# A change to a kernel

A Trainium2 kernel in Tile for eight cores. Each change is traced through the code before it is run; then its result is given, and at the end why.

## The inputs

From the reference program:

~~~python
kernel_name = 'mk_seq_preln_d2_jaxref_r4_9c5523'
~~~

The reference program's inputs, by name, type and shape, before any split over the cores:

~~~text
L0_attn_x: bfloat16 [16, 512, 256]
L0_attn_Wq: bfloat16 [256, 256]
L0_attn_bq: bfloat16 [256]
L0_attn_Wk: bfloat16 [256, 256]
L0_attn_bk: bfloat16 [256]
L0_attn_Wv: bfloat16 [256, 256]
L0_attn_bv: bfloat16 [256]
L0_attn_Wo: bfloat16 [256, 256]
L0_attn_bo: bfloat16 [256]
L0_ffn_W_r: bfloat16 [256, 256]
L0_ffn_W_k: bfloat16 [256, 256]
L0_ffn_W_v: bfloat16 [256, 256]
L0_ffn_mu_r: bfloat16 [256]
L0_ffn_mu_k: bfloat16 [256]
L1_attn_q_w: bfloat16 [256, 256]
L1_attn_k_w: bfloat16 [256, 256]
L1_attn_v_w: bfloat16 [256, 256]
L1_attn_o_w: bfloat16 [256, 256]
L1_ffn_wf: bfloat16 [256, 256]
L1_ffn_uf: bfloat16 [256, 256]
L1_ffn_bf: bfloat16 [256]
L1_ffn_wi: bfloat16 [256, 256]
L1_ffn_ui: bfloat16 [256, 256]
L1_ffn_bi: bfloat16 [256]
L1_ffn_wc: bfloat16 [256, 256]
L1_ffn_uc: bfloat16 [256, 256]
L1_ffn_bc: bfloat16 [256]
L1_ffn_wo: bfloat16 [256, 256]
L1_ffn_uo: bfloat16 [256, 256]
L1_ffn_bo: bfloat16 [256]
L1_ffn_in_c: bfloat16 [256]
~~~

## The kernel

This version passes the check below. Parts that the changes do not touch are left out, as marked.

~~~python
import ml_dtypes
import numpy as np
import concourse.bass as bass
from concourse import mybir
from concourse.libnrt import ArmIdentity
from concourse.replica_groups import get_dma_mask_from_physical
BF = mybir.dt.bfloat16
F32 = mybir.dt.float32
ACT = mybir.ActivationFunctionType
OP = mybir.AluOpType
EPS = 1e-5
GROUPS = [list(range(8))]
EXP_SHIFT = -40.0
REC_LO = 1e-30
REC_HI = 1e25
WARM = 26
def input_shard_spec():
    return {}
def _constants():
    bf = ml_dtypes.bfloat16
    ident = np.eye(128, dtype=np.float32)
    p = np.arange(128)[:, None]
# ... lines 23 to 48 left out
def kernel(tc, ins, outs):
    nc = tc.nc
    out = outs[0]
    V, S, G, T, SY = nc.vector, nc.scalar, nc.gpsimd, nc.tensor, nc.sync
    from contextlib import ExitStack
    with ExitStack() as outer:
        cp = outer.enter_context(tc.sbuf_pool(name="const", bufs=1))
        es = outer.enter_context(ExitStack())
        x2pool = es.enter_context(tc.sbuf_pool(name="x2pool", bufs=1))
        recs = cp.tile([128, 16, 16], F32, name="recs")
        flags = cp.tile([128, 8], F32, name="flags")
        V.memset(flags[:], 256.0)
        done = [0]
        wp = es.enter_context(tc.sbuf_pool(name="work", bufs=2))
        pp = es.enter_context(tc.sbuf_pool(name="pt", bufs=5))
        kmp = es.enter_context(tc.sbuf_pool(name="km", bufs=3))
        early = ExitStack()
        psS = es.enter_context(tc.psum_pool(name="psS", bufs=2))
        psV = es.enter_context(tc.psum_pool(name="psV", bufs=2))
        psM = es.enter_context(tc.psum_pool(name="psM", bufs=2))
        ep = early.enter_context(tc.sbuf_pool(name="early", bufs=1))
        def mm(o, l, r, start, stop):
            T.matmul(o, lhsT=l, rhs=r, start=start, stop=stop, skip_group_check=True)
        def in_order(insts):
            for a, b in zip(insts, insts[1:]):
                tc.add_manual_dep(b.ins, a.ins.name, mybir.DependencyInfo(mybir.DependencyClass.NoSync, mybir.DependencyReason.DATA))
# ... lines 75 to 77 left out
        pid = SY.partition_id()
        xin = {}
        x = ins["L0_attn_x"]
        def load_x(w):
            t = ep.tile([128, 1024], BF, name=f"x_{w}")
            src = x[bass.ds(pid + 8 * w, 1), :, :].rearrange("o (p q) c -> p (o q c)", q=4)
            SY.dma_start(out=t[:], in_=src)
            xin[w] = t[:].rearrange("p (q c) -> p q c", q=4)
        def load_w(name, eng):
            t = (cp if name in ("L1_attn_v_w", "L1_attn_o_w") else ep).tile([128, 2, 256], BF, name="w_" + name)
            eng.dma_start(out=t[:], in_=ins[name][:, :].rearrange("(k p) o -> p k o", p=128))
            return t
        csm = cp.tile([128, 140], BF, name="csm")
        load_x(0)
        S.dma_start(out=csm[:], in_=small_d[:, :])
        ident, m16, m32 = csm[:, 0:128], csm[:, 128:136], csm[:, 136:140]
        warm = cp.tile([128, 512], BF, name="warm")
        V.memset(warm[:], 0.0)
        wps = psS.tile([128, 2, 512], F32, name="s")
        for i in range(WARM):
            mm(wps[:, 0, :], warm[:, 0:128], warm[:], i == 0, i == WARM - 1)
        rows = cp.tile([128, 256], BF, name="rows")
        V.memset(rows[:], 0.0)
        ROW = ["L0_attn_bo", "L0_attn_bq", "L0_attn_bk", "L0_attn_bv", "L0_ffn_mu_r", "L0_ffn_mu_k", "L1_ffn_in_c",
               "L1_ffn_bo", "L1_ffn_bf", "L1_ffn_bi", "L1_ffn_bc"]
        def load_row(i, eng):
            eng.dma_start(out=rows[i:i + 1, :], in_=ins[ROW[i]][:].unsqueeze(0))
        wk0 = load_w("L0_attn_Wk", S)
        wq0 = load_w("L0_attn_Wq", SY)
        for i in (2, 1, 3, 4, 5):
            load_row(i, S)
        for i in (0, 6, 7, 8, 9, 10):
            load_row(i, G)
        wv0 = load_w("L0_attn_Wv", SY)
        wo0 = load_w("L0_attn_Wo", SY)
        nat = {}
# ... lines 114 to 116 left out
        wq1p = cp.tile([128, 2, 16, 32], BF, name="wq1p")
        wk1p = cp.tile([128, 2, 16, 32], BF, name="wk1p")
        for t, n in ((wq1p, "q_w"), (wk1p, "k_w")):
            G.memset(t[:], 0.0)
            for k in range(2):
                SY.dma_start(out=t[:, k, :, 0:16], in_=ins["L1_attn_" + n][k * 128:(k + 1) * 128, :].rearrange("p (h d) -> p h d", d=16))
        v1, o1 = [load_w("L1_attn_" + n, SY) for n in ("v_w", "o_w")]
        cbig = cp.tile([128, 2560], BF, name="cbig_sb")
        SY.dma_start(out=cbig[:], in_=big_d[:, :])
        cQ = cbig[:, 0:2048].rearrange("p (g n) -> p g n", g=4)
        cK = cbig[:, 2048:2560]
        for n in ("wf", "uf", "wi", "ui", "wc", "uc", "wo", "uo"):
            nat["L1_ffn_" + n] = load_w("L1_ffn_" + n, SY)
        crow = cp.tile([128, 256], BF, name="crow")
        V.memset(crow[:], 0.0)
        psR = psM.tile([128, 2, 16], BF, name="m")
        for k in range(2):
            T.transpose(out=psR[:, k, :], in_=rows[0:16, k * 128:(k + 1) * 128], identity=csm[0:16, 0:16])
        cols = cp.tile([128, 2, 16], F32, name="cols")
        S.activation(out=cols[:], in_=psR[:], func=ACT.Copy)
        colsb = cp.tile([128, 2, 16], BF, name="colsb")
        S.activation(out=colsb[:], in_=psR[:], func=ACT.Copy)
        mskf = cp.tile([128, 12], F32, name="mskf")
        V.tensor_copy(out=mskf[:], in_=csm[:, 128:140])
        def col(i, k):
            return cols[:, k, i:i + 1]
        sel = cp.tile([128, 5, 128], BF, name="sel")
        for j, (i, sc) in enumerate(((0, 1.0), (7, 1.0), (9, 0.5), (8, 0.5), (10, 1.0))):
            V.tensor_scalar(out=sel[:, j, :], in0=ident[:, i:i + 1].to_broadcast([128, 128]), scalar1=sc, scalar2=None, op0=OP.mult)
        e0 = sel[:, 0, :]
        mhalf = cp.tile([128, 4], F32, name="mhalf")
        G.memset(mhalf[:], -0.5)
        vaug = []
        for i in range(2):
            t = cp.tile([128, 4, 16, 17], BF, name=f"vaug{i}")
            G.memset(t[:, :, :, 16:17], 1.0)
            vaug.append(t)
        def layernorm(src, name, tight=False):
            xn = wp.tile([128, 4, 256], BF, name="xn")
            st = wp.tile([128, 4, 6], F32, name="st")
            mv = wp.tile([128, 4, 2], F32, name="mv")
            rs = wp.tile([128, 4], F32, name="rs")
            ve = wp.tile([128, 4], F32, name="ve")
            seq = []
            for q in (0, 2):
                for i in (q, q + 1):
                    seq.append(V.bn_stats(out=st[:, i, :], in_=src[:, i, :]))
                for i in (q, q + 1):
                    seq.append(V.bn_aggr(out=mv[:, i, :], in_=st[:, i, :]))
                seq.append(V.tensor_scalar(out=ve[:, q:q + 2], in0=mv[:, q:q + 2, 1], scalar1=EPS, scalar2=None, op0=OP.add))
                G.tensor_tensor(out=rs[:, q:q + 2], in0=ve[:, q:q + 2], in1=mhalf[:, 0:2], op=OP.pow)
            for q in range(4):
                seq.append(V.tensor_scalar(out=xn[:, q, :], in0=src[:, q, :], scalar1=mv[:, q, 0:1], scalar2=rs[:, q:q + 1],
                                           op0=OP.subtract, op1=OP.mult))
            if tight:
                in_order(seq)
            return xn
        def transpose_in(xn, wide=False):
            ps = psS.tile([128, 2, 1024], BF, name="s") if wide else psM.tile([128, 2, 512], BF, name="m")
            for q in range(4):
                for k in range(2):
                    T.transpose(out=ps[:, k, q * 128:(q + 1) * 128], in_=xn[:, q, k * 128:(k + 1) * 128], identity=ident)
            return ps
        def feat_plain(xn, wide=False):
            ps = transpose_in(xn, wide)
            t = wp.tile([128, 2, 512], BF, name="xnT")
            V.tensor_copy(out=t[:, 0, :], in_=ps[:, 0, 0:512])
            S.activation(out=t[:, 1, :], in_=ps[:, 1, 0:512], func=ACT.Copy)
            return t
        def feat_natural(xn):
            ps = transpose_in(xn)
            t = wp.tile([128, 2, 512], BF, name="xnT")
            V.tensor_copy(out=t[:].rearrange("p k (t q) -> p k q t", q=4), in_=ps[:].rearrange("p k (q t) -> p k q t", q=4))
            return t
        fbuf = []
        for i in range(2):
            t = cp.tile([128, 2, 514], BF, name=f"fbuf{i}")
            G.memset(t[:, :, 384:386], 0.0)
            fbuf.append(t)
        def feat_ffn(xn, w):
            ps = transpose_in(xn)
            t = fbuf[w]
            V.tensor_copy(out=t[:, :, 0:384], in_=ps[:, :, 0:384])
            V.tensor_copy(out=t[:, :, 386:514], in_=ps[:, :, 384:512])
            return t
        def make_v(xnT, wv, w):
            va = vaug[w]
            for half in range(2):
                ps = psM.tile([128, 2, 256], F32, name="m")
                for a in range(2):
                    kt = half * 2 + a
                    for k in range(2):
                        mm(ps[:, a, :], xnT[:, k, kt * 128:(kt + 1) * 128], wv[:, k, :], a == 0 and k == 0, a == 1 and k == 1)
                yield
                S.activation(out=va[:, half * 2:half * 2 + 2, :, 0:16], in_=ps[:].rearrange("p a (h d) -> p a h d", d=16), func=ACT.Copy)
                yield
        def qkv0(xnT, w):
            qT = ep.tile([128, 2, 512], BF, name=f"qT0_{w}")
            kT = ep.tile([128, 2, 512], BF, name=f"kT0_{w}")
            for g in range(2):
                ps = psM.tile([128, 512], F32, name="m")
                for k in range(2):
                    mm(ps[:], wk0[:, k, g * 128:(g + 1) * 128], xnT[:, k, :], k == 0, k == 1)
                V.tensor_scalar(out=kT[:, g, :], in0=ps[:], scalar1=col(2, g), scalar2=0.25, op0=OP.add, op1=OP.mult)
                ps = psM.tile([128, 512], F32, name="m")
                for k in range(2):
                    mm(ps[:], wq0[:, k, g * 128:(g + 1) * 128], xnT[:, k, :], k == 0, k == 1)
                if w == 0:
                    S.activation(out=qT[:, g, :], in_=ps[:], func=ACT.Identity, bias=col(1, g), scale=1.0)
                else:
                    V.tensor_scalar(out=qT[:, g, :], in0=ps[:], scalar1=col(1, g), scalar2=None, op0=OP.add)
                yield
            yield from make_v(xnT, wv0, w)
            groups = []
            for g in range(2):
                for half in range(2):
                    heads = [(8 * g + 4 * half + r, kT[:, g, :], qT[:, g, :], mskf[:, 4 * half + r:4 * half + r + 1]) for r in range(4)]
                    groups.append((heads, 4 * (2 * g + half)))
            g0[w] = groups
        def qkv1(xnT, w):
            qT = wp.tile([128, 4, 512], BF, name="qT1")
            kT = wp.tile([128, 4, 512], BF, name="kT1")
            for g in range(4):
                ps = psM.tile([128, 512], F32, name="m")
                for k in range(2):
                    mm(ps[:], T_["wk"][:, k, g * 4:(g + 1) * 4, :].rearrange("p h d -> p (h d)"), xnT[:, k, :], k == 0, k == 1)
                V.scalar_tensor_tensor(out=kT[:, g, :], in0=ps[:], scalar=0.25, in1=cK, op0=OP.mult, op1=OP.add)
                ps = psM.tile([128, 512], F32, name="m")
                for k in range(2):
                    mm(ps[:], T_["wq"][:, k, g * 4:(g + 1) * 4, :].rearrange("p h d -> p (h d)"), xnT[:, k, :], k == 0, k == 1)
                V.tensor_tensor(out=qT[:, g, :], in0=ps[:], in1=cQ[:, g, :], op=OP.add)
                yield
            yield from make_v(xnT, v1, w)
            groups = []
            for g in range(4):
                heads = [(4 * g + r, kT[:, g, :], qT[:, g, :], mskf[:, 8 + r:9 + r]) for r in range(4)]
                groups.append((heads, 4 * g))
            g1[w] = groups
        def half_T(o, oT, k):
            ps = psM.tile([128, 512], BF, name="m")
            for q in range(4):
                T.transpose(out=ps[:, q * 128:(q + 1) * 128], in_=o[:, q, k * 128:(k + 1) * 128], identity=ident)
            V.tensor_copy(out=oT[:, k, :], in_=ps[:])
        def attention(groups, va, causal, res, lead=60):
            o = wp.tile([128, 4, 256], BF, name="o")
            if causal:
                packs = [[(0, 0)], [(1, 0)], [(2, 0), (3, 256)]]
            else:
                packs = [[(kb, 0)] for kb in range(4)]
            oT = wp.tile([128, 2, 512], BF, name="oT")
            for heads, h0 in groups:
                km = kmp.tile([128, 4, 512], BF, name="km")
                for r in range(4):
                    V.tensor_scalar(out=km[:, r, :], in0=heads[r][1], scalar1=heads[r][3], scalar2=None, op0=OP.mult)
                pv = psV.tile([128, 4, 4, 17], F32, name="pv")
                todo = []
                first = [True]
                def flush(n, last):
                    while len(todo) > n:
                        blocks, pt, pair = todo.pop(0)
                        for kb, off in blocks:
                            for r2 in range(2):
                                r = 2 * pair + r2
                                h = heads[r][0]
                                for qt in range(kb if causal else 0, 4):
                                    c = off + (qt - (kb if causal else 0)) * 128
                                    fin = last and not todo and (kb, off) == blocks[-1] and r2 == 1 and qt == 3
                                    mm(pv[:, qt, r, :], pt[:, r2, c:c + 128], va[:, kb, h, :], first[0], fin)
                                    first[0] = False
                for blocks in packs:
                    for pair in range(2):
                        sp = psS.tile([128, 2, 512], F32, name="s")
                        pt = pp.tile([128, 2, 512], BF, name="pt")
                        hp = tc.high_priority(offset=lead)
                        hp.__enter__()
                        for r2 in range(2):
                            h, _, qA, _ = heads[2 * pair + r2]
                            kA = km[:, 2 * pair + r2, :]
                            for i, (kb, off) in enumerate(blocks):
                                q0 = 128 * kb if causal else 0
                                width = 512 - q0
                                mm(sp[:, r2, off:off + width], kA[:, kb * 128:(kb + 1) * 128], qA[:, q0:512],
                                   i == 0, i == len(blocks) - 1)
                        kb, off = blocks[-1]
                        W = off + (512 - 128 * kb if causal else 512)
                        S.activation(out=pt[:, :, 0:W], in_=sp[:, :, 0:W], func=ACT.Exp, bias=EXP_SHIFT, scale=1.0)
                        hp.__exit__(None, None, None)
                        if causal:
                            if len(blocks) == 1:
                                d = pt[:, :, 0:128]
                                pat = [[0, 2], [1, 128]]
                            else:
                                d = pt[:].rearrange("p r (a b) -> p r a b", b=256)[:, :, :, 0:128]
                                pat = [[0, 2], [0, 2], [1, 128]]
                            G.affine_select(out=d, in_=d, pattern=pat, compare_op=OP.is_ge, fill=0.0, base=0, channel_multiplier=-1)
                        todo.append((blocks, pt, pair))
                        flush(2, False)
                        yield
                flush(0, True)
                rec = recs[:, done[0], :].rearrange("p (a b) -> p a b", a=4)
                done[0] += 1
                V.reciprocal(out=rec, in_=pv[:, :, :, 16])
                V.tensor_tensor(out=o[:, :, h0 * 16:h0 * 16 + 64].rearrange("p q (h d) -> p q h d", h=4), in0=pv[:, :, :, 0:16], in1=rec.unsqueeze(3).to_broadcast([128, 4, 4, 16]), op=OP.mult)
                if h0 in (4, 12):
                    half_T(o, oT, h0 // 8)
            res.append(oT)
        def out_proj(oT, wo, natural, xsrc, xdst):
            for half in range(2):
                ps = psM.tile([128, 2, 256], F32, name="m")
                for k in range(2):
                    for a in range(2):
                        q = half * 2 + a
                        l = oT[:, k, :].rearrange("p (t q) -> p q t", q=4)[:, q, :] if natural else oT[:, k, q * 128:(q + 1) * 128]
                        mm(ps[:, a, :], l, wo[:, k, :], a == 0 and k == 0, a == 1 and k == 1)
                V.tensor_tensor(out=xdst[:, half * 2:half * 2 + 2, :], in0=xsrc[:, half * 2:half * 2 + 2, :], in1=ps[:], op=OP.add)
                yield
        def ffn(x1, w):
            xn = layernorm(x1, "f")
            for _ in range(4):
                yield
# ... lines 337 to 339 left out
            ka = wp.tile([128, 2, 512], BF, name="ka")
            for m in range(2):
                ps = psM.tile([128, 512], F32, name="m")
# ... lines 343 to 349 left out
                t = wp.tile([128, 512], BF, name="krelu")
# ... lines 351 to 355 left out
            x2 = x2pool.tile([128, 4, 256], F32, name=f"x2_{w}")
            for half in range(2):
                ps = psM.tile([128, 2, 256], F32, name="m")
# ... lines 359 to 364 left out
                th = wp.tile([128, 2, 256], F32, name="th")
                S.activation(out=th[:], in_=ps[:], func=ACT.Tanh, scale=0.5)
                ps2 = psM.tile([128, 2, 256], F32, name="m")
# ... lines 368 to 371 left out
                u = wp.tile([128, 2, 256], F32, name="u")
# ... lines 373 to 377 left out
        def wtrans(name):
            ps = psM.tile([128, 2, 256], BF, name="m")
            for ic in range(2):
                for oc in range(2):
                    T.transpose(out=ps[:, ic, oc * 128:(oc + 1) * 128], in_=nat[name][:, oc, ic * 128:(ic + 1) * 128], identity=ident)
            return ps
        def wT_scaled(name, scale):
            ps = wtrans(name)
            t = cp.tile([128, 2, 256], BF, name="T_" + name)
            nc.vector.tensor_scalar(out=t[:], in0=ps[:], scalar1=scale, scalar2=None, op0=OP.mult)
            return t
        shift_t = cp.tile([128, 1], F32, name="shift_t")
        G.memset(shift_t[:], EXP_SHIFT)
        g0, g1, x2s, T_ = {}, {}, {}, {}
        omu = cp.tile([128, 2, 2], F32, name="omu")
        S.activation(out=omu[:], in_=cols[:, :, 4:6], func=ACT.Copy, scale=-1.0, bias=1.0)
        mus = {n: (cols[:, :, 4 + i], omu[:, :, i]) for i, n in enumerate("rk")}
        def wT_mu(name, n):
            ps = wtrans(name)
            res = []
            for i in range(2):
                t = cp.tile([128, 2, 256], BF, name=f"T{i}_" + name)
                for k in range(2):
                    V.tensor_scalar(out=t[:, k, :], in0=ps[:, k, :], scalar1=mus[n][i][:, k:k + 1], scalar2=None, op0=OP.mult)
                res.append(t)
            return res
        def prep0():
            ps = psM.tile([1, 256], F32, name="m")
            for k in range(2):
                mm(ps[:], colsb[:, k, 3:4], wo0[:, k, :], k == 0, k == 1)
            V.tensor_tensor(out=crow[0:1, :], in0=ps[:], in1=rows[0:1, :], op=OP.add)
            ps = psM.tile([128, 256], F32, name="m")
            mm(ps[:], e0, crow[:], True, True)
            crb = cp.tile([128, 256], F32, name="crb")
            V.tensor_copy(out=crb[:], in_=ps[:])
            T_["crb"] = crb
            for w in range(2):
                xc = ep.tile([128, 4, 256], F32, name=f"x1_{w}")
                G.tensor_tensor(out=xc[:], in0=xin[w], in1=crb[:].unsqueeze(1).to_broadcast([128, 4, 256]), op=OP.add)
                xcs[w] = xc
            T_["wq"], T_["wk"] = wq1p, wk1p
# ... lines 419 to 422 left out
            T_["v"] = wT_scaled("L0_ffn_W_v", 0.5)
            yield
        xn0 = layernorm(xin[0], "a", tight=True)
        for _ in qkv0(feat_plain(xn0, wide=True), 0):
            pass
        def side1():
            xn1 = layernorm(xin[1], "a")
            yield
            t = feat_plain(xn1)
            yield
            yield from qkv0(t, 1)
            yield from prep0()
            yield from wl_prep()
        WL = {}
        xcs = {}
        def wl_prep():
            for n, sc in (("wf", 0.5), ("uf", 0.25), ("wi", 0.5), ("ui", 0.25), ("wc", 1.0), ("uc", 0.5), ("wo", 1.0), ("uo", 0.5)):
                WL[n] = wT_scaled("L1_ffn_" + n, sc)
                yield
        def post0(o, w):
            x1 = xcs[w]
            yield from out_proj(o, wo0, False, x1, x1)
            yield from ffn(x1, w)
            yield
            xn = layernorm(x2s[w], "b")
            for _ in range(4):
                yield
            xnT = feat_natural(xn)
            yield
            yield
            yield from qkv1(xnT, w)
        def chain(*gens):
            for g in gens:
                yield from g
        def weave(main, side, nside, nmain):
            done = 0
            for i, _ in enumerate(main):
                while done < nside and done * nmain < (i + 1) * nside:
                    if next(side, "end") == "end":
                        done = nside
                        break
                    done += 1
            for _ in side:
                pass
        oA0, oB0, oA1, oB1 = [], [], [], []
        weave(attention(g0[0], vaug[0], False, oA0, 60), side1(), 22, 30)
        weave(attention(g0[1], vaug[1], False, oB0, 60), post0(oA0[0], 0), 33, 30)
        weave(attention(g1[0], vaug[0], True, oA1, 60), post0(oB0[0], 1), 33, 14)
        wl = WL
        WX = [wl[n] for n in ("wi", "wf", "wc")]
        WU = [wl[n] for n in ("ui", "uf", "uc")]
        xr, xr2T = {}, {}
        early.close()
        lp = es.enter_context(tc.sbuf_pool(name="late", bufs=1))
        redo_path = False
        def keep_warm(pool, name, rhs, n):
            ps = pool.tile([128, 512], F32, name=name)
            for i in range(n):
                mm(ps[:], warm[:, 0:128], rhs, i == 0, i == n - 1)
        def fin1(o, w):
            xs = wp.tile([128, 4, 256], BF, name="xs")
            r = cp.tile([128, 1024], BF, name=f"xr_{w}")
            with tc.collective(replica_groups=GROUPS, shared_outs=[r[:]], sems=2) as cc:
                op = out_proj(o, o1, True, x2s[w], xs)
                n = []
                for half in range(2):
                    next(op)
                    hs = slice(half * 512, (half + 1) * 512)
                    n.append(cc.remote_dma_broadcast_einops(r[:, hs], xs[:].rearrange("p q c -> p (q c)")[:, hs], remote_sem=cc.sems[half],
                                                            rearrange="R (S p) f -> S (R p) f", sizes={"S": 8, "p": 16}))
                for half in range(2):
                    cc.wait_inc(cc.sems[half], n[half], acquire=[r[:, half * 512:(half + 1) * 512]])
            if w == 1 and not redo_path:
                keep_warm(psS, "s", xs[:].rearrange("p q c -> p (q c)")[:, 0:512], 7)
            xr[w] = r[:].rearrange("p (q c) -> p q c", q=4)
            yield
        def recv_ln(w):
            xn = layernorm(xr[w], "c", tight=w == 1)
            yield
            ps = transpose_in(xn, wide=w == 1)
            t = x2pool.tile([128, 2, 512], BF, name=f"xr2T_{w}")
            V.tensor_copy(out=t[:, 0, :], in_=ps[:, 0, 0:512])
            if w == 1:
                S.activation(out=t[:, 1, :], in_=ps[:, 1, 0:512], func=ACT.Copy)
            else:
                V.tensor_copy(out=t[:, 1, :], in_=ps[:, 1, :])
            xr2T[w] = t
            yield
        state = []
        def init_state(pool):
            sbf = pool.tile([128, 2, 64], BF, name="sbf_init")
            for k in range(2):
                sth = pool.tile([128, 4, 64], F32, name=f"sth_init{k}")
                S.activation(out=sth[:, 3, :], in_=col(6, k).to_broadcast([128, 64]), func=ACT.Copy, scale=2.0)
                S.activation(out=sbf[:, k, :], in_=col(6, k).to_broadcast([128, 64]), func=ACT.Copy, scale=2.0)
                state.append((sth, sbf[:, k, :]))
        init_state(cp)
        def scan_step(w, tl):
            ps = psM.tile([128, 2, 3, 64], F32, name="m")
            xt = xr2T[w][:].rearrange("p k (q t r) -> p k q t r", q=4, t=8)[:, :, :, tl, :]
            late = w == 1 and tl == 0
            n_mm = [0]
            def acc(o_, l_, r_):
                n_mm[0] += 1
                mm(o_, l_, r_, n_mm[0] == 1, n_mm[0] == 30)
            def x_part():
                for k in range(2):
                    for h in range(2):
                        for m in range(3):
                            acc(ps[:, h, m, :].rearrange("p (q r) -> p q r", q=4), WX[m][:, k, h * 128:(h + 1) * 128], xt[:, k, :, :])
            if not late:
                x_part()
            for h in range(2):
                for m in range(3):
                    acc(ps[:, h, m, :], rows[:, h * 128:(h + 1) * 128], sel[:, 2 + m, 0:64])
            for k in range(2):
                for h in range(2):
                    for m in range(3):
                        acc(ps[:, h, m, :], WU[m][:, k, h * 128:(h + 1) * 128], state[k][1])
            if late:
                x_part()
            last = w == 1 and tl == 7
            if last and not redo_path:
                keep_warm(psM, "m", state[1][1].unsqueeze(1).to_broadcast([128, 8, 64]), 6)
            prod = wp.tile([128, 2, 2, 64], F32, name="prod")
            nb = wp.tile([128, 2, 64], BF, name="nb")
            seq = []
            for h in range(2):
                th = state[h][0]
                S.activation(out=th[:, 0:3, :], in_=ps[:, h, :, :], func=ACT.Tanh)
                seq.append(V.scalar_tensor_tensor(out=prod[:, h, :, :], in0=th[:, 0:2, :], scalar=1.0, in1=th[:, 2:4, :], op0=OP.add, op1=OP.mult))
                if not last:
                    seq.append(V.scalar_tensor_tensor(out=nb[:, h, :], in0=prod[:, h, 1, :], scalar=0.5, in1=prod[:, h, 0, :], op0=OP.mult, op1=OP.add))
            if last:
                V.scalar_tensor_tensor(out=nb[:], in0=prod[:, :, 1, :], scalar=0.5, in1=prod[:, :, 0, :], op0=OP.mult, op1=OP.add)
            for h in range(2):
                nt = None
                if not last:
                    nt = wp.tile([128, 4, 64], F32, name=f"sth{h}{tl % 2}")
                    seq.append(V.scalar_tensor_tensor(out=nt[:, 3, :], in0=prod[:, h, 1, :], scalar=0.5, in1=prod[:, h, 0, :], op0=OP.mult, op1=OP.add))
                state[h] = (nt, nb[:, h, :], nb)
            if w == 1:
                in_order(seq)
        def tailgen(o, w):
            yield from fin1(o, w)
            yield from recv_ln(w)
            for t in range(8):
                scan_step(w, t)
                yield
        weave(attention(g1[1], vaug[1], True, oB1, 60), tailgen(oA1[0], 0), 14, 20)
        for _ in tailgen(oB1[0], 1):
            pass
        ev = [lp.tile([128, 8, 1024], BF, name=f"every{w}") for w in range(2)]
        for w in range(2):
            for r in range(1, 8):
                G.memset(ev[w][:, r, :], 0.0)
        yps = []
        for w in range(2):
            ps = psS.tile([128, 4, 256], F32, name="s")
            for q in range(4):
                for k in range(2):
                    mm(ps[:, q, :], xr2T[w][:, k, q * 128:(q + 1) * 128], wl["wo"][:, k, :], q % 2 == 0 and k == 0, False)
                mm(ps[:, q, :], sel[:, 1, :], rows[:], False, False)
            yps.append(ps)
        zb = cp.tile([128, 2, 4, 8, 16], BF, name="zb")
        zsrc = state[0][2][:].rearrange("p k (q r) -> p k q r", q=4)
        for half in range(2):
            hs = slice(2 * half, 2 * half + 2)
            for k in range(2):
                V.tensor_copy(out=zb[:, k, hs, :, :], in_=zsrc[:, k, hs, :].unsqueeze(2).to_broadcast([128, 2, 8, 16]))
        for w in range(2):
            for half in range(2):
                hs = slice(2 * half, 2 * half + 2)
                for q in (2 * half, 2 * half + 1):
                    for k in range(2):
                        z = zb[:, k, q, :, :].rearrange("p a b -> p (a b)")
                        mm(yps[w][:, q, :], z, wl["uo"][:, k, :], False, q % 2 == 1 and k == 1)
                th = wp.tile([128, 2, 256], BF, name="oth")
                S.activation(out=th[:], in_=yps[w][:, hs, :], func=ACT.Tanh)
                V.tensor_tensor(out=ev[w][:, 0, half * 512:(half + 1) * 512].rearrange("p (q c) -> p q c", q=2), in0=th[:],
                                in1=xr[w][:, hs, :], op=OP.add)
        phys = {a.logical: a for a in (ArmIdentity(k, n=128) for k in range(128))}
        inlo = lp.tile([128, 256], F32, name="inlo")
        inhi = lp.tile([128, 256], F32, name="inhi")
        rv = recs[:].rearrange("p a b -> p (a b)")
        V.tensor_scalar(out=inlo[:], in0=rv, scalar1=REC_LO, scalar2=None, op0=OP.is_ge)
        V.scalar_tensor_tensor(out=inhi[:], in0=rv, scalar=REC_HI, in1=inlo[:], op0=OP.is_le, op1=OP.mult)
        V.tensor_reduce(out=flags[:, 0:1], in_=inhi[:], axis=mybir.AxisListType.X, op=OP.add)
        chunks = [(w, slice(half * 512, (half + 1) * 512)) for w in range(2) for half in range(2)]
        with tc.collective(replica_groups=GROUPS, shared_outs=[ev[0][:, 1:8, :], ev[1][:, 1:8, :], flags[:, 1:8]], sems=5) as cc:
            for arm in tc.SwitchCoreId([mybir.EngineType.Pool], n=128):
# ... lines 614 to 616 left out
                if me:
                    cc.remote_dma(flags[:, me:me + 1], flags[:, 0:1], remote_sem=cc.sems[4], pid=dst.pnc, routing_id=dst.rid,
                                  dma_engine_mask=get_dma_mask_from_physical(arm.pa.phys, dst.phys))
                    for c, (w, cs) in enumerate(chunks):
                        cc.remote_dma(ev[w][:, me, cs], ev[w][:, 0, cs], remote_sem=cc.sems[c], pid=dst.pnc, routing_id=dst.rid,
                                      dma_engine_mask=get_dma_mask_from_physical(arm.pa.phys, dst.phys))
                else:
                    cc.wait_entry_barrier(synchronizes=[ev[0][:, 1:8, :], ev[1][:, 1:8, :], flags[:, 1:8]])
                    n = sum(bin(get_dma_mask_from_physical(phys[base + r].pa.phys, dst.phys)).count("1") for r in range(1, 8))
# ... lines 626 to 629 left out
        def rows_of(w, t, r):
            return out[8 * w + t, :, :].rearrange("(r p q) c -> p r (q c)", r=8, p=16)[:, r, :]
        def own(w, cs, e):
            e.dma_start(out=out[8 * w:8 * w + 8, 0:64, :].rearrange("t (p q) c -> t p (q c)", p=16)[:, :, cs], in_=ev[w][:, 0, cs])
        def theirs(w, cs):
            for t in range(8):
                e = SY if t % 2 == 0 else S
                e.dma_start(out=rows_of(w, t, slice(1, 8))[:, :, cs], in_=ev[w][16 * t:16 * t + 16, 1:8, cs])
# ... lines 638 to 645 left out
        fmin = lp.tile([128, 1], F32, name="fmin")
        good = lp.tile([128, 1], BF, name="good")
        ones = lp.tile([128, 1], BF, name="ones")
        bad = cp.tile([1, 1], mybir.dt.int32, name="bad")
        V.memset(ones[:], 1.0)
        V.tensor_reduce(out=fmin[:], in_=flags[:], axis=mybir.AxisListType.X, op=OP.min)
        V.tensor_scalar(out=good[:], in0=fmin[:], scalar1=255.5, scalar2=None, op0=OP.is_ge)
        ps = psM.tile([1, 1], F32, name="m")
        mm(ps[:], good[:], ones[:], True, True)
        V.tensor_scalar(out=bad[:], in0=ps[:], scalar1=127.5, scalar2=None, op0=OP.is_lt)
        es.close()
        redo = nc.values_load(bad[0:1, 0:1], min_val=0, max_val=1)
        def attention_exact(groups, va, causal, o):
            for heads, h0 in groups:
                km = kmp.tile([128, 4, 512], BF, name="km")
                for r in range(4):
                    V.tensor_scalar(out=km[:, r, :], in0=heads[r][1], scalar1=heads[r][3], scalar2=None, op0=OP.mult)
                for r in range(4):
                    h, _, qA, _ = heads[r]
                    for qt in range(4):
                        nb = qt + 1 if causal else 4
                        n = 128 * nb
                        sp = psS.tile([128, 512], F32, name="sx")
                        mm(sp[:, 0:n], qA[:, qt * 128:(qt + 1) * 128], km[:, r, 0:n], True, True)
                        sc = wp.tile([128, 512], F32, name="sc")
# ... lines 671 to 674 left out
                        mx = wp.tile([128, 1], F32, name="mx")
                        V.tensor_reduce(out=mx[:], in_=sc[:, 0:n], axis=mybir.AxisListType.X, op=OP.max)
                        V.tensor_scalar(out=mx[:], in0=mx[:], scalar1=-1.0, scalar2=None, op0=OP.mult)
                        pq = wp.tile([128, 512], BF, name="pq")
                        S.activation(out=pq[:, 0:n], in_=sc[:, 0:n], func=ACT.Exp, bias=mx[:, 0:1], scale=1.0)
                        tp = psS.tile([128, 4, 128], BF, name="tp")
                        for kb in range(nb):
                            T.transpose(out=tp[:, kb, :], in_=pq[:, kb * 128:(kb + 1) * 128], identity=ident)
                        pT = wp.tile([128, 4, 128], BF, name="pT")
                        V.tensor_copy(out=pT[:, 0:nb, :], in_=tp[:, 0:nb, :])
                        pv = psS.tile([128, 17], F32, name="pvx")
                        for kb in range(nb):
                            mm(pv[:], pT[:, kb, :], va[:, kb, h, :], kb == 0, kb == nb - 1)
                        rc = wp.tile([128, 1], F32, name="rc")
                        V.reciprocal(out=rc[:], in_=pv[:, 16:17])
                        V.tensor_scalar(out=o[:, qt, h * 16:h * 16 + 16], in0=pv[:, 0:16], scalar1=rc[:, 0:1], scalar2=None, op0=OP.mult)
        def drain(gen):
            for _ in gen:
                pass
        x3d = nc.dram_tensor("x3_redo", [16, 512, 256], BF, kind="Internal")
        redo_path = True
        with tc.If(redo != 0), ExitStack() as rs:
# ... lines 697 to 703 left out
            with tc.For_i(0, 16, 1) as b:
                xt_ = ep.tile([128, 4, 256], BF, name="xb")
# ... lines 706 to 708 left out
                x1 = ep.tile([128, 4, 256], F32, name="x1")
                V.tensor_tensor(out=x1[:], in0=xt_[:], in1=T_["crb"][:].unsqueeze(1).to_broadcast([128, 4, 256]), op=OP.add)
                o = wp.tile([128, 4, 256], BF, name="o")
                attention_exact(g0[0], vaug[0], False, o)
                oT = wp.tile([128, 2, 512], BF, name="oT")
# ... lines 714 to 719 left out
                o = wp.tile([128, 4, 256], BF, name="o")
                attention_exact(g1[0], vaug[0], True, o)
                oT = wp.tile([128, 2, 512], BF, name="oT")
                for k in range(2):
                    half_T(o, oT, k)
                xs = wp.tile([128, 4, 256], BF, name="xs")
                drain(out_proj(oT, o1, True, x2s[0], xs))
                SY.dma_start(out=x3d[bass.ds(b, 1), :, :].rearrange("o (p q) c -> p (o q c)", q=4), in_=xs[:].rearrange("p q c -> p (q c)"))
            with tc.For_i(0, 512, 64) as j:
                for w in range(2):
                    xr_ = ep.tile([128, 1024], BF, name=f"xr_redo{w}")
# ... lines 731 to 741 left out
                for w in range(2):
                    fo = ep.tile([128, 1024], BF, name=f"fo_redo{w}")
                    for half in range(2):
                        ps = psM.tile([128, 2, 256], F32, name="m")
# ... lines 746 to 752 left out
                        th = wp.tile([128, 2, 256], BF, name="oth")
# ... lines 754 to 759 left out
~~~

## The check

Each version is built for the chip and then run in the instruction-level simulator with its race detector on. The run must end, and the outputs must be finite and agree with the reference within bounds. A version can fail by a data race, a semaphore race, a deadlock, NaN or inf, wrong values, a read of memory that it has not written, or a refusal by the build. The simulator fills memory that was never written with NaN and refuses most reads of bytes that still belong to an earlier tile. Tile gives a tile its slot at its first write; tiles of one tag take their slots in the order in which the code first writes them, while other ready work may be reordered; a deadlock over slots is found when the kernel is built. The race detector takes semaphore waits and drains, with what follows from them, as order. Queue order serves between TensorE's matmuls and transposes, except in the row-tile case below; on another engine it does not order a compute instruction's write after an earlier compute instruction's read, whatever the distance. It also counts as data races, when nothing orders them, two engines on one PSUM bank and 32-partition quadrant, reads included; two matmuls from different row tiles of one tiling mode into one bank and quadrant; and two Pool instructions in which different Q7 cores both read or both write the same 16 partitions, the cores being counted from each operand's start partition. A wait on an engine's compute instruction covers its earlier compute instructions. Most reads of SBUF or PSUM bytes last written under another tensor's name are refused, padding included.

## Change 1, to the kernel above

~~~diff
--- before.py
+++ after.py
@@ -68,7 +68,7 @@
         psM = es.enter_context(tc.psum_pool(name="psM", bufs=2))
         ep = early.enter_context(tc.sbuf_pool(name="early", bufs=1))
         def mm(o, l, r, start, stop):
-            T.matmul(o, lhsT=l, rhs=r, start=start, stop=stop, skip_group_check=True)
+            return T.matmul(o, lhsT=l, rhs=r, start=start, stop=stop, skip_group_check=True)
         def in_order(insts):
             for a, b in zip(insts, insts[1:]):
                 tc.add_manual_dep(b.ins, a.ins.name, mybir.DependencyInfo(mybir.DependencyClass.NoSync, mybir.DependencyReason.DATA))
@@ -101,13 +101,13 @@
         ROW = ["L0_attn_bo", "L0_attn_bq", "L0_attn_bk", "L0_attn_bv", "L0_ffn_mu_r", "L0_ffn_mu_k", "L1_ffn_in_c",
                "L1_ffn_bo", "L1_ffn_bf", "L1_ffn_bi", "L1_ffn_bc"]
         def load_row(i, eng):
-            eng.dma_start(out=rows[i:i + 1, :], in_=ins[ROW[i]][:].unsqueeze(0))
+            return eng.dma_start(out=rows[i:i + 1, :], in_=ins[ROW[i]][:].unsqueeze(0))
         wk0 = load_w("L0_attn_Wk", S)
         wq0 = load_w("L0_attn_Wq", SY)
-        for i in (2, 1, 3, 4, 5):
+        for i in (2, 1, 4, 5, 3, 0):
             load_row(i, S)
-        for i in (0, 6, 7, 8, 9, 10):
-            load_row(i, G)
+        mhalf = cp.tile([128, 4], F32, name="mhalf")
+        G.memset(mhalf[:], -0.5)
         wv0 = load_w("L0_attn_Wv", SY)
         wo0 = load_w("L0_attn_Wo", SY)
         nat = {}
@@ -129,12 +129,12 @@
             nat["L1_ffn_" + n] = load_w("L1_ffn_" + n, SY)
         crow = cp.tile([128, 256], BF, name="crow")
         V.memset(crow[:], 0.0)
-        psR = psM.tile([128, 2, 16], BF, name="m")
+        psR = psM.tile([128, 2, 6], BF, name="m")
         for k in range(2):
-            T.transpose(out=psR[:, k, :], in_=rows[0:16, k * 128:(k + 1) * 128], identity=csm[0:16, 0:16])
-        cols = cp.tile([128, 2, 16], F32, name="cols")
+            T.transpose(out=psR[:, k, :], in_=rows[0:6, k * 128:(k + 1) * 128], identity=csm[0:6, 0:6])
+        cols = cp.tile([128, 2, 6], F32, name="cols")
         S.activation(out=cols[:], in_=psR[:], func=ACT.Copy)
-        colsb = cp.tile([128, 2, 16], BF, name="colsb")
+        colsb = cp.tile([128, 2, 6], BF, name="colsb")
         S.activation(out=colsb[:], in_=psR[:], func=ACT.Copy)
         mskf = cp.tile([128, 12], F32, name="mskf")
         V.tensor_copy(out=mskf[:], in_=csm[:, 128:140])
@@ -144,14 +144,13 @@
         for j, (i, sc) in enumerate(((0, 1.0), (7, 1.0), (9, 0.5), (8, 0.5), (10, 1.0))):
             V.tensor_scalar(out=sel[:, j, :], in0=ident[:, i:i + 1].to_broadcast([128, 128]), scalar1=sc, scalar2=None, op0=OP.mult)
         e0 = sel[:, 0, :]
-        mhalf = cp.tile([128, 4], F32, name="mhalf")
-        G.memset(mhalf[:], -0.5)
         vaug = []
         for i in range(2):
             t = cp.tile([128, 4, 16, 17], BF, name=f"vaug{i}")
             G.memset(t[:, :, :, 16:17], 1.0)
             vaug.append(t)
-        def layernorm(src, name, tight=False):
+        tight_end, pows = [None], []
+        def layernorm(src, name, tight=False, after=None):
             xn = wp.tile([128, 4, 256], BF, name="xn")
             st = wp.tile([128, 4, 6], F32, name="st")
             mv = wp.tile([128, 4, 2], F32, name="mv")
@@ -164,24 +163,33 @@
                 for i in (q, q + 1):
                     seq.append(V.bn_aggr(out=mv[:, i, :], in_=st[:, i, :]))
                 seq.append(V.tensor_scalar(out=ve[:, q:q + 2], in0=mv[:, q:q + 2, 1], scalar1=EPS, scalar2=None, op0=OP.add))
-                G.tensor_tensor(out=rs[:, q:q + 2], in0=ve[:, q:q + 2], in1=mhalf[:, 0:2], op=OP.pow)
+                p_ = G.tensor_tensor(out=rs[:, q:q + 2], in0=ve[:, q:q + 2], in1=mhalf[:, 0:2], op=OP.pow)
+                pows.append(p_)
             for q in range(4):
                 seq.append(V.tensor_scalar(out=xn[:, q, :], in0=src[:, q, :], scalar1=mv[:, q, 0:1], scalar2=rs[:, q:q + 1],
                                            op0=OP.subtract, op1=OP.mult))
             if tight:
-                in_order(seq)
+                in_order(([after] if after else []) + seq)
+                tight_end[0] = seq[-1]
             return xn
         def transpose_in(xn, wide=False):
-            ps = psS.tile([128, 2, 1024], BF, name="s") if wide else psM.tile([128, 2, 512], BF, name="m")
+            if wide:
+                ps = [psM.tile([128, 512], BF, name="m"), psS.tile([128, 512], BF, name="s")]
+            else:
+                both = psM.tile([128, 2, 512], BF, name="m")
+                ps = [both[:, 0, :], both[:, 1, :]]
             for q in range(4):
                 for k in range(2):
-                    T.transpose(out=ps[:, k, q * 128:(q + 1) * 128], in_=xn[:, q, k * 128:(k + 1) * 128], identity=ident)
-            return ps
+                    T.transpose(out=ps[k][:, q * 128:(q + 1) * 128], in_=xn[:, q, k * 128:(k + 1) * 128], identity=ident)
+            if wide:
+                return [p[:] for p in ps]
+            return both
         def feat_plain(xn, wide=False):
             ps = transpose_in(xn, wide)
             t = wp.tile([128, 2, 512], BF, name="xnT")
-            V.tensor_copy(out=t[:, 0, :], in_=ps[:, 0, 0:512])
-            S.activation(out=t[:, 1, :], in_=ps[:, 1, 0:512], func=ACT.Copy)
+            ps = ps if wide else [ps[:, 0, :], ps[:, 1, :]]
+            V.tensor_copy(out=t[:, 0, :], in_=ps[0])
+            S.activation(out=t[:, 1, :], in_=ps[1], func=ACT.Copy)
             return t
         def feat_natural(xn):
             ps = transpose_in(xn)
@@ -257,6 +265,7 @@
             for q in range(4):
                 T.transpose(out=ps[:, q * 128:(q + 1) * 128], in_=o[:, q, k * 128:(k + 1) * 128], identity=ident)
             V.tensor_copy(out=oT[:, k, :], in_=ps[:])
+        lastpt, exps = [None], []
         def attention(groups, va, causal, res, lead=60):
             o = wp.tile([128, 4, 256], BF, name="o")
             if causal:
@@ -299,8 +308,9 @@
                                    i == 0, i == len(blocks) - 1)
                         kb, off = blocks[-1]
                         W = off + (512 - 128 * kb if causal else 512)
-                        S.activation(out=pt[:, :, 0:W], in_=sp[:, :, 0:W], func=ACT.Exp, bias=EXP_SHIFT, scale=1.0)
+                        e_ = S.activation(out=pt[:, :, 0:W], in_=sp[:, :, 0:W], func=ACT.Exp, bias=EXP_SHIFT, scale=1.0)
                         hp.__exit__(None, None, None)
+                        exps.append(e_)
                         if causal:
                             if len(blocks) == 1:
                                 d = pt[:, :, 0:128]
@@ -310,6 +320,7 @@
                                 pat = [[0, 2], [0, 2], [1, 128]]
                             G.affine_select(out=d, in_=d, pattern=pat, compare_op=OP.is_ge, fill=0.0, base=0, channel_multiplier=-1)
                         todo.append((blocks, pt, pair))
+                        lastpt[0] = pt
                         flush(2, False)
                         yield
                 flush(0, True)
@@ -423,10 +434,13 @@
             T_["v"] = wT_scaled("L0_ffn_W_v", 0.5)
             yield
         xn0 = layernorm(xin[0], "a", tight=True)
+        head_end = tight_end[0]
+        late_rows = [load_row(i, G) for i in (6, 7, 8, 9, 10)]
+        in_order([pows[1], late_rows[0]])
         for _ in qkv0(feat_plain(xn0, wide=True), 0):
             pass
         def side1():
-            xn1 = layernorm(xin[1], "a")
+            xn1 = layernorm(xin[1], "a", tight=True, after=head_end)
             yield
             t = feat_plain(xn1)
             yield
@@ -483,6 +497,8 @@
             xs = wp.tile([128, 4, 256], BF, name="xs")
             r = cp.tile([128, 1024], BF, name=f"xr_{w}")
             with tc.collective(replica_groups=GROUPS, shared_outs=[r[:]], sems=2) as cc:
+                if w == 1 and not redo_path:
+                    keep_warm(psS, "s", lastpt[0][:, 0, :], 3)
                 op = out_proj(o, o1, True, x2s[w], xs)
                 n = []
                 for half in range(2):
@@ -501,22 +517,29 @@
             yield
             ps = transpose_in(xn, wide=w == 1)
             t = x2pool.tile([128, 2, 512], BF, name=f"xr2T_{w}")
-            V.tensor_copy(out=t[:, 0, :], in_=ps[:, 0, 0:512])
+            ps = ps if w == 1 else [ps[:, 0, :], ps[:, 1, :]]
+            V.tensor_copy(out=t[:, 0, :], in_=ps[0])
             if w == 1:
-                S.activation(out=t[:, 1, :], in_=ps[:, 1, 0:512], func=ACT.Copy)
+                S.activation(out=t[:, 1, :], in_=ps[1], func=ACT.Copy)
             else:
-                V.tensor_copy(out=t[:, 1, :], in_=ps[:, 1, :])
+                V.tensor_copy(out=t[:, 1, :], in_=ps[1])
             xr2T[w] = t
             yield
         state = []
         def init_state(pool):
+            ps = psM.tile([128, 2, 16], BF, name="m")
+            for k in range(2):
+                T.transpose(out=ps[:, k, :], in_=rows[0:16, k * 128:(k + 1) * 128], identity=csm[0:16, 0:16])
+            inc = pool.tile([128, 2], F32, name="inc")
+            V.tensor_copy(out=inc[:], in_=ps[:, :, 6])
             sbf = pool.tile([128, 2, 64], BF, name="sbf_init")
             for k in range(2):
                 sth = pool.tile([128, 4, 64], F32, name=f"sth_init{k}")
-                S.activation(out=sth[:, 3, :], in_=col(6, k).to_broadcast([128, 64]), func=ACT.Copy, scale=2.0)
-                S.activation(out=sbf[:, k, :], in_=col(6, k).to_broadcast([128, 64]), func=ACT.Copy, scale=2.0)
+                for o_ in (sth[:, 3, :], sbf[:, k, :]):
+                    V.tensor_scalar(out=o_, in0=inc[:, k:k + 1].to_broadcast([128, 64]), scalar1=2.0, scalar2=None, op0=OP.mult)
                 state.append((sth, sbf[:, k, :]))
         init_state(cp)
+        lastmm, newest = {}, [None]
         def scan_step(w, tl):
             ps = psM.tile([128, 2, 3, 64], F32, name="m")
             xt = xr2T[w][:].rearrange("p k (q t r) -> p k q t r", q=4, t=8)[:, :, :, tl, :]
@@ -524,7 +547,7 @@
             n_mm = [0]
             def acc(o_, l_, r_):
                 n_mm[0] += 1
-                mm(o_, l_, r_, n_mm[0] == 1, n_mm[0] == 30)
+                newest[0] = mm(o_, l_, r_, n_mm[0] == 1, n_mm[0] == 30)
             def x_part():
                 for k in range(2):
                     for h in range(2):
@@ -539,11 +562,11 @@
                 for h in range(2):
                     for m in range(3):
                         acc(ps[:, h, m, :], WU[m][:, k, h * 128:(h + 1) * 128], state[k][1])
+            if w == 1 and tl >= 6:
+                lastmm[7 - tl] = newest[0]
             if late:
                 x_part()
             last = w == 1 and tl == 7
-            if last and not redo_path:
-                keep_warm(psM, "m", state[1][1].unsqueeze(1).to_broadcast([128, 8, 64]), 6)
             prod = wp.tile([128, 2, 2, 64], F32, name="prod")
             nb = wp.tile([128, 2, 64], BF, name="nb")
             seq = []
@@ -551,7 +574,8 @@
                 th = state[h][0]
                 S.activation(out=th[:, 0:3, :], in_=ps[:, h, :, :], func=ACT.Tanh)
                 seq.append(V.scalar_tensor_tensor(out=prod[:, h, :, :], in0=th[:, 0:2, :], scalar=1.0, in1=th[:, 2:4, :], op0=OP.add, op1=OP.mult))
-                if not last:
+            if not last:
+                for h in range(2):
                     seq.append(V.scalar_tensor_tensor(out=nb[:, h, :], in0=prod[:, h, 1, :], scalar=0.5, in1=prod[:, h, 0, :], op0=OP.mult, op1=OP.add))
             if last:
                 V.scalar_tensor_tensor(out=nb[:], in0=prod[:, :, 1, :], scalar=0.5, in1=prod[:, :, 0, :], op0=OP.mult, op1=OP.add)
@@ -576,14 +600,18 @@
         for w in range(2):
             for r in range(1, 8):
                 G.memset(ev[w][:, r, :], 0.0)
-        yps = []
+        yps = {}
         for w in range(2):
-            ps = psS.tile([128, 4, 256], F32, name="s")
-            for q in range(4):
-                for k in range(2):
-                    mm(ps[:, q, :], xr2T[w][:, k, q * 128:(q + 1) * 128], wl["wo"][:, k, :], q % 2 == 0 and k == 0, False)
-                mm(ps[:, q, :], sel[:, 1, :], rows[:], False, False)
-            yps.append(ps)
+            seq = [lastmm[w]]
+            for half in range(2):
+                ps = (psS if w == 0 else psV).tile([128, 2, 256], F32, name="s" if w == 0 else "pv")
+                for a in range(2):
+                    q = 2 * half + a
+                    for k in range(2):
+                        seq.append(mm(ps[:, a, :], xr2T[w][:, k, q * 128:(q + 1) * 128], wl["wo"][:, k, :], a == 0 and k == 0, False))
+                    seq.append(mm(ps[:, a, :], sel[:, 1, :], rows[:], False, False))
+                yps[w, half] = ps
+            in_order(seq)
         zb = cp.tile([128, 2, 4, 8, 16], BF, name="zb")
         zsrc = state[0][2][:].rearrange("p k (q r) -> p k q r", q=4)
         for half in range(2):
@@ -596,9 +624,9 @@
                 for q in (2 * half, 2 * half + 1):
                     for k in range(2):
                         z = zb[:, k, q, :, :].rearrange("p a b -> p (a b)")
-                        mm(yps[w][:, q, :], z, wl["uo"][:, k, :], False, q % 2 == 1 and k == 1)
+                        mm(yps[w, half][:, q % 2, :], z, wl["uo"][:, k, :], False, q % 2 == 1 and k == 1)
                 th = wp.tile([128, 2, 256], BF, name="oth")
-                S.activation(out=th[:], in_=yps[w][:, hs, :], func=ACT.Tanh)
+                S.activation(out=th[:], in_=yps[w, half][:], func=ACT.Tanh)
                 V.tensor_tensor(out=ev[w][:, 0, half * 512:(half + 1) * 512].rearrange("p (q c) -> p q c", q=2), in0=th[:],
                                 in1=xr[w][:, hs, :], op=OP.add)
         phys = {a.logical: a for a in (ArmIdentity(k, n=128) for k in range(128))}
~~~

### Trace

1. Hunks in order:
 - `mm` and `load_row` return their instruction.
 - Rows 0 to 5 load on the Activation queue; the early GpSimd row loads go; `mhalf` moves up.
 - `psR`, `cols`, `colsb` shrink from 16 to 6 columns.
 - `layernorm` gains `after`, and records `tight_end` and `pows`.
 - `transpose_in(wide)` uses one "m" tile and one "s" tile of [128, 512] BF instead of one two-bank "s" tile; `feat_plain` and `recv_ln` follow.
 - `attention` records `e_` in `exps` and `pt` in `lastpt`.
 - Rows 6 to 10 load on GpSimd, row 6 ordered after `pows[1]`; `xn1` is ordered behind `head_end`.
 - `fin1` with w = 1 adds `keep_warm(psS, "s", lastpt[0][:, 0, :], 3)`.
 - `init_state` transposes rows 0 to 15 itself and scales on VectorE.
 - `scan_step` records `lastmm`, drops its warm matmuls and reorders `nb`.
 - `yps` becomes four one-bank tiles in tags "s" and "pv", ordered behind `lastmm[w]`.

2. Row loads. `V.memset(rows[:], 0.0)` covers all 128 partitions, and rows 0 to 5 land through `(2, 1, 4, 5, 3, 0)`. The transpose reads `rows[0:6, ...]` with `csm[0:6, 0:6]`, so K is 6 and the output is [128, 6]. Does the second output start legally in PSUM? It starts at 6 * 2 = 12 bytes, a multiple of 4, and holds an even count of 6. The Trainium skill's PSUM page says a 2-byte transpose writes in aligned word pairs, and that condition holds here for k = 0 (byte 0) and k = 1 (byte 12).

3. Readers of `cols`. The printed ones are `col(2, g)`, `col(1, g)`, `cols[:, :, 4:6]`, `cols[:, :, 4 + i]` with i at most 1, and `colsb[:, k, 3:4]`; all stay below 6. Column 6 was read only by the old `init_state`, which now takes `ps[:, :, 6]` from its own [128, 2, 16] transpose. That transpose reads rows 0 to 15: rows 0 to 10 by DMA, 11 to 15 from the memset. `late_rows` is issued in the code before `init_state(cp)`, so the tracked write precedes the read.

4. Ordering edges. `in_order([pows[1], late_rows[0]])` joins two GpSimd instructions; `pows[1]` is the q = 2 power of `xn0`, coded earlier. `head_end` is the last `tensor_scalar` of `xn0`, coded before every statistic of `xn1`. Could an edge close a cycle with the slots? Each edge points forward in code order, and slots of a tag are also taken in code order, so a cycle through these edges looks unlikely. `mhalf` is now written before its first reader, under the same name.

5. Wide transpose. The first tile is 1 KiB in an "m" bank, the second 1 KiB in an "s" slot. `ps[k][:, q * 128:(q + 1) * 128]` fills all 512 columns over q = 0..3. VectorE reads `ps[0]` and ScalarE reads `ps[1]`, in separate banks. The non-wide callers still receive the tile `both`, so `feat_natural` and `feat_ffn` index it as before. Shapes agree.

6. `attention` and `lastpt`. `pt = pp.tile([128, 2, 512], BF, name="pt")` has five slots. After `weave(attention(g1[1], vaug[1], True, ...), ...)`, `lastpt[0]` is the tile of the last group, last pack, pair 1. The causal packs are `[(0, 0)]`, `[(1, 0)]`, `[(2, 0), (3, 256)]`. The width is `W = off + (512 - 128 * kb ...)`:
 - first pack: 0 + 512 = 512;
 - middle pack: 0 + 384 = 384;
 - last pack: 256 + 128 = 384.
The only Exp write of that last tile is therefore `pt[:, :, 0:384]`.

7. Does `affine_select` fill the rest? For the two-block pack `d` is `pt[:].rearrange("p r (a b) -> p r a b", b=256)[:, :, :, 0:128]`, that is columns 0:128 and 256:384, inside the written range. The PV matmuls of `flush` read c + 128 at most: for kb = 2, 0 to 256; for kb = 3, 256 to 384. So attention itself never touches columns 384:512 of this tile.

8. The new reader in `fin1(o, 1)`: `keep_warm(psS, "s", lastpt[0][:, 0, :], 3)`. In `keep_warm`, `rhs` goes whole into `mm(ps[:], warm[:, 0:128], rhs, ...)` with `ps` [128, 512], so all 512 columns of plane r = 0 are streamed. Columns 384:512 of that plane have no writer under this tile. Is there a guard? The condition is `w == 1 and not redo_path`. `redo_path` is False on this call, and `tailgen(oB1[0], 1)` reaches it directly. Does an earlier tile own those bytes? Each non-causal attention makes 4 groups * 4 packs * 2 pairs = 32 `pt` tiles of width 512 over five slots, so every slot's columns 384:512 carry an earlier `pt` tile's values. The simulator refuses a read of such bytes. The result being thrown away does not help, since the refusal is on the operand read.

9. `init_state` and `scan_step`. `inc` is written by VectorE from one PSUM input at an even byte; both broadcasts read it afterwards. `nb[0]` and `nb[1]` now follow both `prod` writes, with unchanged operands. `lastmm[7 - tl]` yields key 1 at tl = 6 and key 0 at tl = 7; neither step is `late`, so `newest[0]` is the last WU matmul.

10. `yps`. Each half is 2 * 256 * 4 = 2048 bytes, one bank; "pv" tiles were 1088 bytes, also one bank, so the total stays 4 + 2 + 2 = 8 banks. `a == 0 and k == 0` starts each bank once. The second half's columns find their bits clear and are overwritten, then accumulated by the later matmuls; that matches the skill's PSUM rule of one `first_mm` per bank. Dimensions `[:, q % 2, :]` and `yps[w, half][:]` match `th`.

11. Parts of the redo path and of `ffn` are left out; no verdict rests on them. The step 8 read occurs on every schedule, in the ordinary path before the scan of window 1, and no printed line fills the missing 128 columns. No build refusal or cycle was found ahead of it. The forecast is a refused read of bytes belonging to an earlier `pt` tile.

Verdict before the run: it reads memory that it has not written, or goes out of bounds (chance of passing: 4 in 100).

### Result

The version read memory that it had not written, or went out of bounds.

~~~text
concourse.bass_interp.WorkerFailure: Worker process crashed during simulation: 1 (exit code 1), 2 (exit code 1), 3 (exit code 1), 4 (exit code 1), 5 (exit code 1), 6 (exit code 1), 7 (exit code 1), 8 (exit code 1)
Worker 1 raised RuntimeError: Attempt to read data for sbuf tensor pt_2882 (id: 298) accessed memory that's potentially conflicting with
- pt_2828 (line 298, id: 293)
(The other workers' errors are in this exception's `raised`, and on stderr.)
~~~

## Trying a fix

Steps 6 and 8 found it: `pt_2882` (id 298) is the last tile, `pt_2828` (id 293) likely the 512-wide one five earlier. The warm operand must be 512 written columns; `lastpt[0][:, :, 0:256]` gives them from both planes without shrinking the matmul.

~~~diff
--- before.py
+++ after.py
@@ -499,5 +499,5 @@
             with tc.collective(replica_groups=GROUPS, shared_outs=[r[:]], sems=2) as cc:
                 if w == 1 and not redo_path:
-                    keep_warm(psS, "s", lastpt[0][:, 0, :], 3)
+                    keep_warm(psS, "s", lastpt[0][:, :, 0:256], 3)
                 op = out_proj(o, o1, True, x2s[w], xs)
                 n = []
~~~

The last Exp writes columns 0:384 of both planes, so two times 256 columns are all written, and they fill `ps[:]` of 512 columns. The risk is the three-dimensional operand against a flat output, but the kernel's former warm call used a [128, 8, 64] operand that way. No tile or slot is added. A second fault behind the crash, in `init_state`, the `yps` edges or left-out redo lines, remains possible. Chance of passing: 86 in 100.

The patched version passed the check.

The run confirms that the 512 streamed columns are now all written; the patched version was not run on a chip. It cures the read without added order, keeps three full-width warm matmuls and gives up nothing of the change. "must be 512 written columns" holds only while `keep_warm` writes the whole `ps[:]`; a narrower output with an equally narrow written operand would be another place to mend. The forecast's guess about left-out redo lines showed no fault.

## Why change 1 failed

The rule that decides the case comes from the stated check: most reads of bytes that still belong to an earlier tile are refused, a matmul operand's too, even for a product that is thrown away. Before the change no warm-up matmul read a `pt` tile: they streamed `warm`, `xs` or the state, in columns already written.

Only the checker objects: the stale columns reach only a warm-up PSUM tile that no printed line reads, and by the Trainium skill's page "PSUM — Partial Sum Buffer" a later `first_mm` matmul in that bank clears the bits, so no later product is added to them. That was not run on a chip.

The trace in hindsight. The forecast was right. Step 8 decided it, resting on the widths of step 6 and the filled columns of step 7; all recount correctly. The result settles that discarding the product does not excuse the operand read, and that the earlier owner is another `pt` tile. Step 11 set the left-out `ffn` and redo lines aside, and the verdict did not need them. The patched version passed, so the check found no second fault behind this read.

To carry over. When a warm-up matmul borrows a live tile as its operand, compare the slice it streams with the columns that tile's own writers filled, above all where a pack or mask varies the width.
